# A change to a kernel

A Trainium2 kernel in raw Bass. Each change is traced through the code before it is run; then its result is given, and at the end why.

## The inputs

The reference program's inputs, by name, type and shape:

~~~text
x: float32 [64, 64, 512]
cond_2048: float32 [64, 512]
L0_cond_W_emb: float32 [512, 1024]
L0_cond_b_emb: float32 [1024]
L0_cond_g_norm: float32 [512]
L0_cond_W_qkv: float32 [512, 1536]
L0_cond_g_q: float32 [32]
L0_cond_g_k: float32 [32]
L0_cond_W_out: float32 [512, 512]
L2_cond_W_ih: float32 [512, 1536]
L2_cond_W_hh: float32 [512, 1536]
L2_cond_b_ih: float32 [1536]
L2_cond_b_hh: float32 [1536]
L3_cond_coupling: float32 [512, 512]
L3_cond_bias: float32 [512]
~~~

## The kernel

This version passes the check below. Parts that the changes do not touch are left out, as marked.

~~~python
from contextlib import ExitStack
import concourse.bass as bass
from concourse import mybir
ALU = mybir.AluOpType
ACT = mybir.ActivationFunctionType
AX = mybir.AxisListType
F32 = mybir.dt.float32
F16 = mybir.dt.float16
I32 = mybir.dt.int32
WS = 64.0
PART = 128
EPS = 1e-6
HEADS = 16
DT, EPSILON, ALPHA, BETA, CLAMP = 0.01, 0.08, 0.7, 0.8, 20.0
HALF = DT / 2
BH, BF = BETA * HALF * EPSILON, BETA * DT * EPSILON
HHE = DT * DT * EPSILON / 6
E2_W = -HALF * HALF * EPSILON
E3_Q = -0.5 * (1 - DT * HALF * EPSILON)
E3_W = -0.5 * DT * HALF * EPSILON * (1 - BH)
E3_Q2 = -0.5 * DT * HALF * EPSILON
S_Q = -2 / 3 + HHE * (1 - BH)
S_W = -HHE * (1 - BH * (1 - BH))
S_Q2, S_Q3 = 1 / 3 + HHE * BH, 2 / 3 - HHE
P_ALL = DT * EPSILON / 6
P_W = P_ALL * (1 + 2 * (1 - BH) + 2 * (1 - BH * (1 - BH)) + 1 - BF * (1 - BH * (1 - BH)))
P_KEEP, P_SHIFT = 1 - BETA * P_W, ALPHA * P_W
P_Q = P_W + P_ALL * (-2 - 2 * (1 - BH) - 1 + BF * (1 - BH))
P_Q2, P_Q3, P_Q4 = P_ALL * (2 - 2 * BH + BF * BH), P_ALL * (2 - BF), P_ALL
class Pair:
    def __init__(self, n, half, u):
        self.n, self.half, self.u = n, half, u
        self.before = half - 1 if u == 0 else half
    def later(self, d, count):
        n = self.n + d
        return None if isinstance(n, int) and n >= count else n
def need(eng, sem, value):
    if isinstance(value, int) and value <= 0:
        return
    eng.wait_ge(sem, value)
def program(nc, x, cond, W_emb, b_emb, g_norm, W_qkv, g_q, g_k, W_out, W_ih, W_hh, b_ih, b_hh,
            coupling, bias, out, rows_dram):
    B, T, D = x.shape
    KC = D // PART
    G3 = W_ih.shape[1]
    DH = D // HEADS
    NPAIR = B // 2
    TOK = 2 * T
    assert TOK == PART and KC == 4 and B == 64 and T == 64
    with ExitStack() as ctx:
        def sb(name, shape, dt=F32, stack=ctx):
            return stack.enter_context(nc.sbuf_tensor(name, shape, dt))
        def sem(name, stack=ctx):
            return stack.enter_context(nc.semaphore(name))
        XR = sb("XR", [PART, T, KC, B])
        condT = sb("condT", [PART, KC, B])
        ident = sb("ident", [PART, PART])
        Wx = sb("Wx", [PART, 2, KC, G3], F16)
        later = dict(
            Wih=Wx, Whh=sb("Whh", [PART, 2, KC, G3], F16), Cp=sb("Cp", [PART, 2, KC, D], F16),
            seedRZ=sb("seedRZ", [PART, 2, KC, B]), seedN=sb("seedN", [PART, 2, KC, B]),
            biasT=sb("biasT", [PART, KC]), biasF=sb("biasF", [PART, KC, B]), alphas=sb("alphas", [PART, 1]), pshift=sb("pshift", [PART, 1]))
        with ExitStack() as attn:
            keep = dict(
                front=sb("front", [PART, 9, D], F32, attn), x_in=[sem(f"x_in{u}", attn) for u in range(2)],
                Wqkv=Wx, Wo=sb("Wo", [PART, 2, KC, D], F16, attn),
                modA=sb("modA", [PART, KC, B], F32, attn), modB=sb("modB", [PART, KC, B], F32, attn),
                WT=sb("WT", [PART, 2, KC, B], F32, attn), lidx=sb("lidx", [PART, 2, KC], F32, attn),
                gqk=sb("gqk", [PART, 1], F32, attn),
                Vbd=[sb(f"Vbd{u}", [PART, 2, 2, HEADS // 2, 64], F16, attn) for u in range(2)])
            with ExitStack() as s:
                setup(nc, s, XR, condT, ident, keep, later, cond, W_emb, b_emb, g_norm, W_qkv, g_q, g_k, b_ih, b_hh, bias, x, rows_dram)
            with ExitStack() as s:
                attention_and_sampling(nc, s, XR, ident, keep, later, x, rows_dram, W_out, coupling, W_hh, W_ih)
        with ExitStack() as s:
            recurrences(nc, s, XR, condT, later, out)
def setup(nc, ctx, XR, condT, ident, keep, later, cond, W_emb, b_emb, g_norm, W_qkv, g_q, g_k, b_ih, b_hh, bias, x, rows_dram):
    B, D = cond.shape
    KC = D // PART
    G3 = W_qkv.shape[1]
    DH = g_q.shape[0]
    Wqkv, modA, modB = keep["Wqkv"], keep["modA"], keep["modB"]
    WT, lidx, gqk, Vbd = keep["WT"], keep["lidx"], keep["gqk"], keep["Vbd"]
    seedRZ, seedN, biasT, alphas, pshift = (later[n] for n in ("seedRZ", "seedN", "biasT", "alphas", "pshift"))
    def sb(name, shape, dt=F32):
        return ctx.enter_context(nc.sbuf_tensor(name, shape, dt))
    def sem(name):
        return ctx.enter_context(nc.semaphore(name))
    room = XR[:, :, :, :].rearrange("p t c b -> p (t c b)")
    wq32 = room[:, 0:KC * G3].rearrange("p (c n) -> p c n", c=KC)
    we32 = room[:, KC * G3:KC * (G3 + 2 * D)].rearrange("p (c n) -> p c n", c=KC)
    bihT = sb("bihT", [PART, 3 * KC])
    bhhT = sb("bhhT", [PART, 3 * KC])
    brz = sb("brz", [PART, 2 * KC])
    condtok = sb("condtok", [B, D])
# ... lines 96 to 102 left out
    i0 = sb("i0", [B, D])
    i0h = sb("i0h", [B, D], F16)
    w1 = sb("w1", [B, D])
    psC = ctx.enter_context(nc.psum_tensor("psC", [PART, KC, B], F32))
    psW = ctx.enter_context(nc.psum_tensor("psW", [PART, KC, B], F32))
    psE = ctx.enter_context(nc.psum_tensor("psE", [PART, 2 * KC, B], F32))
# ... lines 109 to 111 left out
    rows_out = sem("rows_out")
    consts = sem("consts")
    grid_step = sem("grid_step")
    rows_ready, w1_ready = sem("rows_ready"), sem("w1_ready")
# ... lines 116 to 119 left out
    def _(sp):
        sp.dma_start(condtok[:, :], cond).then_inc(cond_in, 16)
        sp.dma_start(we32, W_emb.rearrange("(c p) n -> p c n", p=PART)).then_inc(wemb_in, 16)
        for c in range(KC):
            sp.dma_start(wq32[:, c, :], W_qkv[c * PART:(c + 1) * PART, :]).then_inc(wqkv_in[c], 16)
        for u in range(2):
            sp.dma_start(keep["front"][:, u, :], x[2 * u:2 * u + 2, :, :].rearrange("b t d -> (b t) d")).then_inc(keep["x_in"][u], 16)
        sp.wait_ge(rows_ready, 1)
        sp.dma_start(rows_dram, i0h[:, :]).then_inc(rows_out, 16)
        sp.wait_ge(rows_out, 16)
    @block.gpsimd
    def _(pool):
        nc.gpsimd.memset(ident[:, :], 0.0).then_inc(consts, 1)
        pool.wait_ge(consts, 1)
        nc.gpsimd.affine_select(out=ident[:, :], in_=ident[:, :], compare_op=ALU.not_equal, fill=1.0, base=0,
                                pattern=[[-1, PART]], channel_multiplier=1).then_inc(consts, 1)
        nc.gpsimd.iota(lidx[:, :, :], pattern=[[-1, 2], [PART, KC]], base=0, channel_multiplier=1,
                       allow_small_or_imprecise_dtypes=True).then_inc(consts, 1)
        for v in Vbd:
            nc.gpsimd.memset(v[:, :, :, :, :], 0.0).then_inc(consts, 1)
        nc.gpsimd.memset(alphas[:, :], ALPHA)
        nc.gpsimd.memset(pshift[:, :], P_SHIFT)
        with nc.allow_non_contiguous_dma("small vectors, laid along the partitions"):
            pool.dma_start(bemb[:, :], b_emb.rearrange("(c p) -> p c", p=PART)).then_inc(small_in, 16)
            pool.dma_start(gnorm[:, :], g_norm.rearrange("(c p) -> p c", p=PART)).then_inc(small_in, 16)
            for n, g in enumerate((g_q, g_k)):
                for q in range(PART // DH):
                    pool.dma_start(gq[q * DH:(q + 1) * DH, n:n + 1], g.rearrange("(p a) -> p a", a=1)).then_inc(small_in, 16)
            pool.dma_start(bihT[:, :], b_ih.rearrange("(c p) -> p c", p=PART)).then_inc(small_in, 16)
            pool.dma_start(bhhT[:, :], b_hh.rearrange("(c p) -> p c", p=PART)).then_inc(small_in, 16)
            pool.dma_start(biasT[:, :], bias.rearrange("(c p) -> p c", p=PART)).then_inc(small_in, 16)
    @block.scalar
    def _(act):
        act.wait_ge(cond_T, 1)
        nc.scalar.activation(condT[:, :, :], psC[:, :, :], ACT.Copy).then_inc(cond_kept, 1)
        for c in range(KC):
            act.wait_ge(wqkv_in[c], 16)
            nc.scalar.activation(Wqkv[:, 0, c, :], wq32[:, c, :], ACT.Copy, scale=WS).then_inc(hi_done, 1)
    @block.vector
    def _(dve):
# ... lines 160 to 172 left out
        dve.wait_ge(grid_step, 6)
        v.tensor_tensor(i0[:, :], ir[:, :], igt[:, :], ALU.subtract).then_inc(grid_step, 1)
        dve.wait_ge(grid_step, 7)
        v.tensor_copy(i0h[:, :], i0[:, :]).then_inc(rows_ready, 1)
        v.tensor_tensor(w1[:, :], ix[:, :], i0[:, :], ALU.subtract).then_inc(w1_ready, 1)
        dve.wait_ge(w1_T, 1)
        v.tensor_copy(WT[:, 1, :, :], psW[:, :, :])
        v.tensor_scalar(WT[:, 0, :, :], psW[:, :, :], -1.0, 1.0, ALU.mult, ALU.add)
        for c in range(KC):
            dve.wait_ge(hi_done, c + 1)
            v.scalar_tensor_tensor(out=Wqkv[:, 1, c, :], in0=wq32[:, c, :], scalar=WS, in1=Wqkv[:, 0, c, :],
                                   op0=ALU.mult, op1=ALU.subtract)
        dve.wait_ge(small_in, 16 * (5 + 2 * (PART // DH)))
        v.tensor_tensor(brz[:, :], bihT[:, 0:2 * KC], bhhT[:, 0:2 * KC], ALU.add).then_inc(brz_done, 1)
        v.tensor_scalar(seedN[:, 0, :, :], bhhT[:, 2 * KC:3 * KC].unsqueeze(2).broadcast_to([PART, KC, B]), WS, None, ALU.mult)
# ... lines 188 to 201 left out
    def _(pe):
        pe.wait_ge(consts, 2)
        pe.wait_ge(cond_in, 16)
        for c in range(KC):
# ... lines 206 to 214 left out
            for c in range(KC):
                last = nc.tensor.matmul(psE[:, m, :], we32[:, c, m * PART:(m + 1) * PART], condT[:, c, :],
                                        start=(c == 0), stop=(c == KC - 1))
        last.then_inc(emb_done, 1)
def attention_and_sampling(nc, ctx, XR, ident, keep, later, x, rows_dram, W_out, coupling, W_hh, W_ih):
    B, T, D = x.shape
    KC = D // PART
    G3 = W_ih.shape[1]
    DH = D // HEADS
    NP = B // 2
    Whh, Cp, Wih = later["Whh"], later["Cp"], later["Wih"]
    Wqkv, Wo, modA, modB = keep["Wqkv"], keep["Wo"], keep["modA"], keep["modB"]
    WT, lidx, gqk, Vbd = keep["WT"], keep["lidx"], keep["gqk"], keep["Vbd"]
    def sb(name, shape, dt=F32):
        return ctx.enter_context(nc.sbuf_tensor(name, shape, dt))
    def sem(name):
        return ctx.enter_context(nc.semaphore(name))
    front = keep["front"]
    xtok = [front[:, u, :] for u in range(2)]
    yt = [front[:, 2 + u, :] for u in range(2)]
    xa = front[:, 4, :].rearrange("p (c b t) -> p c b t", c=KC, b=2)
    sq = front[:, 5:7, :]
    xn = [front[:, 7 + u, :].bitcast(F16).rearrange("p (i c n) -> p i c n", i=2, c=KC) for u in range(2)]
    wih32 = [front[:, 3 * j:3 * j + 3, :].rearrange("p a n -> p (a n)") for j in range(3)]
    QK, X = slice(0, 2 * HEADS), slice(2 * HEADS, 2 * HEADS + 1)
    ss, ms, rs, rt = (sb(n, [PART, 2 * HEADS + 1]) for n in ("ss", "ms", "rs", "rt"))
    qn = sb("qn", [PART, 2, D])
    qkT = sb("qkT", [PART, 2, 2, KC, PART], F16)
    S = sb("S", [PART, HEADS, T])
    mx = sb("mx", [PART, 4, 4])
    den = sb("den", [PART, HEADS])
    rden = sb("rden", [PART, HEADS])
    PT = sb("PT", [PART, 2, HEADS // 2, PART], F16)
    oT = sb("oT", [PART, 2, KC, PART], F16)
    x1 = sb("x1", [PART, 2, KC, 2, T], F16)
    rows = [sb(f"rows{u}", [PART, D], F16) for u in range(2)]
    E = [sb(f"E{u}", [PART, 2, KC, D], F16) for u in range(2)]
    um = [sb(f"um{u}", [PART, 2, KC, T]) for u in range(2)]
    room = [E[u][:, :, :, :].rearrange("p t c n -> p (t c n)").bitcast(F32) for u in range(2)]
    wo32, cp32 = (r.rearrange("p (c n) -> p c n", c=KC) for r in room)
    def ps(name, shape):
        return ctx.enter_context(nc.psum_tensor(name, shape, F32))
    psQ = ps("psQ", [PART, 3, D])
    psS = ps("psS", [PART, 4, D])
    psO = ps("psO", [PART, KC, PART])
    psL = [psQ[:, b, :].rearrange("p (v c t) -> p v c t", v=2, c=KC) for b in range(2)]
    psP = psQ[:, 2, :].rearrange("p (c b t) -> p c b t", c=KC, b=2)
    def turned(j):
        return psS[:, j, :].rearrange("p (c n) -> p c n", c=KC)
    x_in = keep["x_in"]
    rows_in = [sem(f"rows_in{u}") for u in range(2)]
    ssx_done, ms_done, rs_step, y_done = sem("ssx_done"), sem("ms_done"), sem("rs_step"), sem("y_done")
    xy_T, xT_kept, xa_done, xb_done = sem("xy_T"), sem("xT_kept"), sem("xa_done"), sem("xb_done")
    xn_hi, xn_ready = sem("xn_hi"), sem("xn_ready")
    qkv_done, sq_done, ssq_done, qn_done = sem("qkv_done"), sem("sq_done"), sem("ssq_done"), sem("qn_done")
    v_hi, v_ready = sem("v_hi"), sem("v_ready")
    qk_T, qk_hi, qk_ready = sem("qk_T"), sem("qk_hi"), sem("qk_ready")
    sc_done, mx_done, sub_done, exp_done = sem("sc_done"), sem("mx_done"), sem("sub_done"), sem("exp_done")
    den_done, rden_done, p_done = sem("den_done"), sem("rden_done"), sem("p_done")
    p_T, pt_hi, pt_ready = sem("p_T"), sem("pt_hi"), sem("pt_ready")
    mix_done, o_hi, o_ready = sem("mix_done"), sem("o_hi"), sem("o_ready")
    proj_done, x1_done, x1_hi, x1_ready = sem("proj_done"), sem("x1_done"), sem("x1_hi"), sem("x1_ready")
    e_built, samp_done, um_done, us_done, x2_done = (sem(n) for n in ("e_built", "samp_done", "um_done", "us_done", "x2_done"))
    passed = sem("passed")
    room_in = [sem(f"room_in{u}") for u in range(2)]
    wo_plus, wo_hi, wo_lo, cT_done, cp_hi, cp_lo, whh_hi, whh_lo, wih_hi, wih_lo = (
        sem(n) for n in ("wo_plus", "wo_hi", "wo_lo", "cT_done", "cp_hi", "cp_lo", "whh_hi", "whh_lo", "wih_hi", "wih_lo"))
    scaled = sem("scaled")
    wih_in = [sem(f"wih_in{j}") for j in range(3)]
    block = ctx.enter_context(nc.Block())
    def turned_coupling(c):
        return (psS[:, 0, :], psS[:, 1, :], psO[:, :, :].rearrange("p c n -> p (c n)"), psQ[:, 2, :])[c]
    LOAD_WHH = {0: (0,), 1: (1, 2), 2: (3,)}
    FIRST, LAST = -2, NP + 3
    def run(eng, slot):
        def at(i):
            def pair(d):
                n = i + d
                return Pair(n, n // 2, n % 2) if 0 <= n < NP else None
            return pair
        for i in range(FIRST, LAST):
            slot(at(i), i)
    @block.sync
    def _(sp):
        def load_x(p):
            if isinstance(p.n, int) and p.n < 2:
                return
            need(sp, xy_T, p.n - 1)
            sp.dma_start(xtok[p.u][:, :], x_rows(p)).then_inc(x_in[p.u], 16)
        def x_rows(p):
            return x[bass.ds(p.n * 2, 2), :, :].rearrange("b t d -> (b t) d")
        def load_rows(p):
            for b in range(2):
                need(sp, e_built, p.n * 2 + b - 1)
                sp.dma_start(rows[b][:, :], rows_dram[bass.ds(p.n * 2 + b, 1), :].rearrange("a n -> (a n)")
                             .partition_broadcast(PART)).then_inc(rows_in[b], 16)
        def load_whh(c):
            if c == 0:
                sp.wait_ge(cT_done, KC)
            elif c == 1:
                sp.wait_ge(wo_lo, 1)
            else:
                sp.wait_ge(whh_lo, c - 1)
            sp.dma_start(room[1 - c % 2][:, 0:G3], W_hh[c * PART:(c + 1) * PART, :]).then_inc(room_in[1 - c % 2], 16)
        def load_wih(c):
            if c == 0:
                sp.wait_ge(qkv_done, NP * 3)
                sp.wait_ge(ssq_done, NP * 2)
                sp.wait_ge(xy_T, NP)
                sp.wait_ge(xn_ready, NP)
            if c == 3:
                sp.wait_ge(wih_lo, 1)
            sp.dma_start(wih32[c % 3], W_ih[c * PART:(c + 1) * PART, :]).then_inc(wih_in[c % 3], 16)
# ... lines 328 to 343 left out
    def _(pool):
        def settled():
            pool.sem_inc(passed, 1)
            return nc.gpsimd
        def low_w(w, c, w32, hi, done):
            pool.wait_ge(hi, c + 1)
            settled().tensor_tensor(w[:, 1, c, :], w32, w[:, 0, c, :], ALU.subtract).then_inc(done, 1)
        def add_taps(p, b):
            pool.wait_ge(um_done, p.n * 2 + b + 1)
            us = um[b][:, 0, :, :]
            settled().tensor_tensor(us, us, um[b][:, 1, :, :], ALU.add).then_inc(us_done, 1)
            pool.wait_ge(us_done, p.n * 2 + b + 1)
            r = XR[:, :, :, bass.ds(p.n * 2 + b, 1)].rearrange("p t c a -> p c (t a)")
            settled().tensor_tensor(r, r, us, ALU.add).then_inc(x2_done, 1)
        def norm_p(p):
            pool.wait_ge(rden_done, p.n + 1)
            settled().tensor_tensor(S[:, :, :], S[:, :, :], rden[:, :].unsqueeze(2).broadcast_to([PART, HEADS, T]), ALU.mult)\
                .then_inc(p_done, 1)
        def low_x1(p):
            pool.wait_ge(x1_hi, p.n * 2 + 2)
            need(pool, samp_done, p.n * 2)
            for b in range(2):
                last = settled().tensor_tensor(x1[:, 1, :, b, :], XR[:, :, :, bass.ds(p.n * 2 + b, 1)].rearrange("p t c a -> p c (t a)"),
                                       x1[:, 0, :, b, :], ALU.subtract)
            last.then_inc(x1_ready, 1)
        def shift_x(p):
            pool.wait_ge(xa_done, p.n + 1)
            settled().tensor_tensor(xa[:, :, :, :], xa[:, :, :, :],
                            modB[:, :, bass.ds(p.n * 2, 2)].unsqueeze(3).broadcast_to([PART, KC, 2, T]), ALU.add)\
                .then_inc(xb_done, 1)
        def low_x(p):
            pool.wait_ge(xn_hi, p.n + 1)
            settled().tensor_tensor(xn[p.u][:, 1, :, :], xa[:, :, :, :].rearrange("p c b t -> p c (b t)"), xn[p.u][:, 0, :, :],
                            ALU.subtract).then_inc(xn_ready, 1)
        def slot(pair, i):
            if p := pair(1):
# ... lines 380 to 394 left out
            if i == 0:
                pool.wait_ge(wo_hi, 1)
                settled().tensor_tensor(Wo[:, 1, :, :], wo32, Wo[:, 0, :, :], ALU.subtract).then_inc(wo_lo, 1)
                low_w(Whh, 0, room[1][:, 0:G3], whh_hi, whh_lo)
        run(pool, slot)
    @block.scalar
    def _(act):
        def a(out, in_, f=ACT.Copy, **k):
            return nc.scalar.activation(out, in_, f, **k)
        def squares_x(p):
            act.wait_ge(x_in[p.u], p.half * 16 + 16)
            need(act, ms_done, p.n)
            need(act, xy_T, p.n - 1)
            a(yt[p.u][:, :], xtok[p.u][:, :], ACT.Square, accum_out=ss[:, X]).then_inc(ssx_done, 1)
        def high_qk(p):
            act.wait_ge(qk_T, p.n + 1)
            need(act, sc_done, p.n)
            a(qkT[:, 0, 0, :, :], turned(0), scale=gqk[:, 0:1]).then_inc(qk_hi, 1)
            a(qkT[:, 0, 1, :, :], turned(1)).then_inc(qk_hi, 1)
        def high_whh(c):
            act.wait_ge(room_in[1 - c % 2], 32 if c < 2 else 48)
            w = room[1 - c % 2][:, 0:G3]
            a(w, w, scale=WS).then_inc(scaled, 1)
            act.wait_ge(scaled, c + 2)
            a(Whh[:, 0, c, :], w).then_inc(whh_hi, 1)
        def high_wih(c):
            act.wait_ge(wih_in[c % 3], 16 if c < 3 else 32)
            a(wih32[c % 3], wih32[c % 3], scale=WS).then_inc(scaled, 1)
            act.wait_ge(scaled, KC + c + 2)
            a(Wih[:, 0, c, :], wih32[c % 3]).then_inc(wih_hi, 1)
        def squares_qk(p, n):
            act.wait_ge(qkv_done, p.n * 3 + n + 1)
            need(act, ssq_done, p.n * 2 + n - 1)
            a(sq[:, n, :], psQ[:, n, :], ACT.Square).then_inc(sq_done, 1)
        def high_v(p):
            act.wait_ge(qkv_done, p.n * 3 + 3)
            need(act, mix_done, p.n - 1)
            for b in range(2):
                for r in range(2):
                    src = psQ[b * T:(b + 1) * T, 2, :].rearrange("p (j r d) -> p j r d", r=2, d=DH)[:, :, r, :]
                    a(Vbd[p.u][r * T:(r + 1) * T, b, 0, :, r * DH:(r + 1) * DH], src).then_inc(v_hi, 1)
        def high_p(p):
            act.wait_ge(p_T, p.n + 1)
            need(act, mix_done, p.n)
            for h in range(2):
                a(PT[:, 0, 4 * h:4 * h + 4, :].rearrange("p (r j) n -> p r (j n)", r=2), psS[:, 2 * h:2 * h + 2, 256:512])\
                    .then_inc(pt_hi, 1)
        def exps(p):
            act.wait_ge(sub_done, p.n + 1)
            a(S[:, :, :], S[:, :, :], ACT.Exp).then_inc(exp_done, 1)
        def high_o(p):
            act.wait_ge(mix_done, p.n + 1)
            need(act, proj_done, p.n)
            a(oT[:, 0, :, :], psO[:, :, :]).then_inc(o_hi, 1)
        def high_x1(p):
            act.wait_ge(x1_done, p.n * 2 + 2)
            need(act, samp_done, p.n * 2)
            for b in range(2):
                a(x1[:, 0, :, b, :], XR[:, :, :, bass.ds(p.n * 2 + b, 1)].rearrange("p t c a -> p c (t a)")).then_inc(x1_hi, 1)
        def keep_xT(p):
            act.wait_ge(xy_T, p.n + 1)
            for b in range(2):
                last = a(XR[:, :, :, bass.ds(p.n * 2 + b, 1)].rearrange("p t c a -> p c (t a)"),
                         psS[:, 2, :].rearrange("p (c b t) -> p c b t", c=KC, b=2)[:, :, b, :])
            last.then_inc(xT_kept, 1)
        def high_x(p):
            act.wait_ge(xb_done, p.n + 1)
            need(act, qkv_done, (p.n - 1) * 3)
            a(xn[p.u][:, 0, :, :], xa[:, :, :, :].rearrange("p c b t -> p c (b t)")).then_inc(xn_hi, 1)
# ... lines 464 to 509 left out
    def _(dve):
        v = nc.vector
        STEPS = 11
        LOWS = (4, 6)
        EARLY = 4
        def low_qk(p, n):
            dve.wait_ge(qk_hi, p.n * 2 + n + 1)
            need(dve, sc_done, p.n)
            if n == 0:
                v.scalar_tensor_tensor(out=qkT[:, 1, 0, :, :], in0=turned(0), scalar=gqk[:, 0:1],
                                       in1=qkT[:, 0, 0, :, :], op0=ALU.mult, op1=ALU.subtract)
            else:
                v.tensor_tensor(qkT[:, 1, 1, :, :], turned(1), qkT[:, 0, 1, :, :], ALU.subtract).then_inc(qk_ready, 1)
        def scale_x(p):
            dve.wait_ge(rs_step, p.n * STEPS + STEPS)
            dve.wait_ge(x_in[p.u], p.half * 16 + 16)
            need(dve, xy_T, p.n - 1)
            v.tensor_scalar(yt[p.u][:, :], xtok[p.u][:, :], rs[:, X], None, ALU.mult).then_inc(y_done, 1)
        def build_tap(p, b, k):
            if k == 0:
                dve.wait_ge(rows_in[b], p.n * 16 + 16)
                need(dve, samp_done, p.n * 2 + b - 1)
                if isinstance(p.n, int) and p.n == 0:
                    dve.wait_ge(whh_lo, KC)
            t, c = k // KC, k % KC
            e = v.tensor_scalar(E[b][:, t, c, :], rows[b][:, :], lidx[:, t, c:c + 1], None, ALU.is_equal)
            if k == 2 * KC - 1:
                e.then_inc(e_built, 1)
        def means(n, qk, x):
            if x:
                dve.wait_ge(ssx_done, x.n + 1)
                last = v.tensor_scalar(ms[:, X], ss[:, X], 1.0 / D, EPS, ALU.mult, ALU.add)
            if qk:
                dve.wait_ge(ssq_done, qk.n * 2 + 2)
                last = v.tensor_scalar(ms[:, QK], ss[:, QK], 1.0 / DH, EPS * WS * WS, ALU.mult, ALU.add)
            last.then_inc(ms_done, 1)
        def rsqrt_step(n, cols, k):
            m, r, t = ms[:, cols], rs[:, cols], rt[:, cols]
            if k == 0:
                dve.wait_ge(ms_done, n + 1)
                o = v.tensor_scalar(t.bitcast(I32), m.bitcast(I32), 1, None, ALU.logical_shift_right)
            else:
                dve.wait_ge(rs_step, n * STEPS + k)
                if k == 1:
# ... lines 554 to 556 left out
                elif k % 3 == 0:
                    o = v.scalar_tensor_tensor(out=t, in0=t, scalar=-0.5, in1=m, op0=ALU.mult, op1=ALU.mult)
                else:
                    o = v.scalar_tensor_tensor(out=r, in0=t, scalar=1.5, in1=r, op0=ALU.add, op1=ALU.mult)
            o.then_inc(rs_step, 1)
        def sums_qk(p, n):
            dve.wait_ge(sq_done, p.n * 2 + n + 1)
            v.tensor_reduce(ss[:, n * HEADS:(n + 1) * HEADS], sq[:, n, :].rearrange("p (h d) -> p h d", d=DH), AX.X, ALU.add)\
                .then_inc(ssq_done, 1)
        def scale_qk(p):
            dve.wait_ge(rs_step, p.n * STEPS + 3 * STEPS)
            need(dve, qk_T, p.n)
            for n in range(2):
                v.tensor_tensor(qn[:, n, :].rearrange("p (h d) -> p h d", d=DH), psQ[:, n, :].rearrange("p (h d) -> p h d", d=DH),
                                rs[:, n * HEADS:(n + 1) * HEADS].unsqueeze(2).broadcast_to([PART, HEADS, DH]), ALU.mult)\
                    .then_inc(qn_done, 1)
        def low_v(p):
            for b in range(2):
                for r in range(2):
                    dve.wait_ge(v_hi, p.n * 4 + 2 * b + 2)
                    src = psQ[b * T:(b + 1) * T, 2, :].rearrange("p (j r d) -> p j r d", r=2, d=DH)[:, :, r, :]
                    dst = Vbd[p.u][r * T:(r + 1) * T, b, :, :, r * DH:(r + 1) * DH]
                    last = v.tensor_tensor(dst[:, 1, :, :], src, dst[:, 0, :, :], ALU.subtract)
            last.then_inc(v_ready, 1)
        def low_p(p):
            for h in range(2):
                dve.wait_ge(pt_hi, p.n * 2 + h + 1)
                hi, lo = (PT[:, i, 4 * h:4 * h + 4, :].rearrange("p (r j) n -> p r (j n)", r=2) for i in range(2))
                last = v.tensor_tensor(lo, psS[:, 2 * h:2 * h + 2, 256:512], hi, ALU.subtract)
            last.then_inc(pt_ready, 1)
        def subtract_max(p):
            sc = psS[:, :, 0:256].rearrange("p r (c k) -> p r c k", c=4)
            dve.wait_ge(sc_done, p.n + 1)
            v.tensor_reduce(mx[:, :, :], sc, AX.X, ALU.max).then_inc(mx_done, 1)
            dve.wait_ge(mx_done, p.n + 1)
            need(dve, p_T, p.n)
            v.tensor_tensor(S[:, :, :].rearrange("p (c r) k -> p r c k", r=4), sc,
                            mx[:, :, :].unsqueeze(3).broadcast_to([PART, 4, 4, T]), ALU.subtract).then_inc(sub_done, 1)
        def weigh_taps(p, b):
            dve.wait_ge(samp_done, p.n * 2 + b + 1)
            need(dve, x2_done, p.n * 2 + b - 1)
            v.tensor_tensor(um[b][:, :, :, :].rearrange("p v c t -> p (v c) t"),
                            psL[b].rearrange("p v c t -> p (v c) t"),
                            WT[:, :, :, bass.ds(p.n * 2 + b, 1)].rearrange("p v c a -> p (v c) a").broadcast_to([PART, 2 * KC, T]),
                            ALU.mult).then_inc(um_done, 1)
        def sum_p(p):
            dve.wait_ge(exp_done, p.n + 1)
            v.tensor_reduce(den[:, :], S[:, :, :], AX.X, ALU.add).then_inc(den_done, 1)
            dve.wait_ge(den_done, p.n + 1)
            need(dve, p_done, p.n)
            v.reciprocal(rden[:, :], den[:, :]).then_inc(rden_done, 1)
        def low_o(p):
            dve.wait_ge(o_hi, p.n + 1)
            v.tensor_tensor(oT[:, 1, :, :], psO[:, :, :], oT[:, 0, :, :], ALU.subtract).then_inc(o_ready, 1)
        def residual(p):
            dve.wait_ge(proj_done, p.n + 1)
            dve.wait_ge(xT_kept, p.n + 1)
            for b in range(2):
                r = XR[:, :, :, bass.ds(p.n * 2 + b, 1)].rearrange("p t c a -> p c (t a)")
                v.scalar_tensor_tensor(out=r, in0=psP[:, :, b, :], scalar=1.0 / (WS * WS), in1=r,
                                       op0=ALU.mult, op1=ALU.add).then_inc(x1_done, 1)
        def modulate(p):
            dve.wait_ge(xy_T, p.n + 1)
            need(dve, xn_ready, p.n)
            v.tensor_tensor(xa[:, :, :, :], psS[:, 3, :].rearrange("p (c b t) -> p c b t", c=KC, b=2),
                            modA[:, :, bass.ds(p.n * 2, 2)].unsqueeze(3).broadcast_to([PART, KC, 2, T]), ALU.mult)\
                .then_inc(xa_done, 1)
        def slot(pair, i):
# ... lines 625 to 668 left out
            if i == -1:
                for c in range(KC):
                    dve.wait_ge(cp_hi, c + 1)
                    v.scalar_tensor_tensor(out=Cp[:, 1, c, :], in0=turned_coupling(c), scalar=WS, in1=Cp[:, 0, c, :],
                                           op0=ALU.mult, op1=ALU.subtract).then_inc(cp_lo, 1)
                dve.wait_ge(room_in[0], 16)
                for c in range(KC):
# ... lines 676 to 680 left out
    def _(pe):
        mm = nc.tensor.matmul
        TERMS = ((0, 0), (0, 1), (1, 0))
        def turn_qk(p):
            pe.wait_ge(qn_done, p.n * 2 + 2)
            need(pe, sub_done, p.n)
            need(pe, pt_ready, p.n)
            need(pe, qk_ready, p.n)
            for n in range(2):
                for c in range(KC):
                    last = nc.tensor.transpose(turned(n)[:, c, :], qn[:, n, c * PART:(c + 1) * PART], ident[:, :])
            last.then_inc(qk_T, 1)
# ... lines 693 to 711 left out
        def turn_p(p):
            pe.wait_ge(p_done, p.n + 1)
            need(pe, pt_ready, p.n)
            late = p.later(3, NP)
            if late is not None:
                need(pe, xT_kept, late + 1)
                need(pe, xa_done, late + 1)
            for j in range(HEADS // 2):
                o = psS[:, j // 2, 256 + (j % 2) * PART:256 + (j % 2 + 1) * PART]
                last = nc.tensor.transpose(o, S[:, 2 * j:2 * j + 2, :].rearrange("p h k -> p (h k)"), ident[:, :])
            last.then_inc(p_T, 1)
        def scores(p):
            pe.wait_ge(qk_ready, p.n + 1)
            late = p.later(2, NP)
            if late is not None:
                need(pe, xT_kept, late + 1)
                need(pe, xa_done, late + 1)
            need(pe, sub_done, p.n)
            need(pe, pt_ready, p.n)
            for c in range(4):
                for b in range(2):
                    for t, (i, j) in enumerate(TERMS):
                        for r in range(4):
                            rows_ = slice(r * DH, (r + 1) * DH)
                            last = mm(psS[b * T:(b + 1) * T, r, c * T:(c + 1) * T],
                                      qkT[rows_, i, 0, c, b * T:(b + 1) * T], qkT[rows_, j, 1, c, b * T:(b + 1) * T],
                                      start=(t == 0), stop=(t == 2))
            last.then_inc(sc_done, 1)
        def sample(p, b):
            pe.wait_ge(e_built, p.n * 2 + b + 1)
            pe.wait_ge(x1_ready, p.n + 1)
            late = p.later(3, NP)
            need(pe, qn_done, NP * 2 if late is None else late * 2 + b + 1)
            need(pe, um_done, p.n * 2 + b - 1)
            o = psL[b]
            for t in range(2):
                for m in range(KC):
                    for c in range(KC):
                        for i in range(2):
                            last = mm(o[:, t, m, :], E[b][:, t, c, m * PART:(m + 1) * PART], x1[:, i, c, b, :],
                                      start=(c == 0 and i == 0), stop=(c == KC - 1 and i == 1))
            last.then_inc(samp_done, 1)
        def mix(p):
            pe.wait_ge(pt_ready, p.n + 1)
            pe.wait_ge(v_ready, p.n + 1)
            need(pe, o_ready, p.n)
            for j in range(HEADS // 2):
                for b in range(2):
                    for t, (i, k) in enumerate(TERMS):
                        last = mm(psO[(j % 2) * 64:(j % 2 + 1) * 64, j // 2, b * T:(b + 1) * T],
                                  Vbd[p.u][:, b, i, j, :], PT[:, k, j, b * T:(b + 1) * T], start=(t == 0), stop=(t == 2))
            last.then_inc(mix_done, 1)
        def proj(p):
            pe.wait_ge(o_ready, p.n + 1)
            late = p.later(2, NP)
            if late is not None:
                need(pe, v_ready, late + 1)
            need(pe, x1_done, p.n * 2)
            for m in range(KC):
                for c in range(KC):
                    for t, (i, j) in enumerate(TERMS):
                        last = mm(psP[:, m, :, :].rearrange("p b t -> p (b t)"), Wo[:, i, c, m * PART:(m + 1) * PART], oT[:, j, c, :],
                                  start=(c == 0 and t == 0), stop=(c == KC - 1 and t == 2))
            last.then_inc(proj_done, 1)
        def turn_x(p):
            pe.wait_ge(y_done, p.n + 1)
            pe.wait_ge(x_in[p.u], p.half * 16 + 16)
            need(pe, sub_done, p.n - 2)
            need(pe, pt_ready, p.n - 3)
            need(pe, xT_kept, p.n)
            need(pe, xa_done, p.n)
            for n, src in ((2, xtok[p.u]), (3, yt[p.u])):
                for c in range(KC):
                    last = nc.tensor.transpose(turned(n)[:, c, :], src[:, c * PART:(c + 1) * PART], ident[:, :])
            last.then_inc(xy_T, 1)
        def slot(pair, i):
# ... lines 788 to 819 left out
def recurrences(nc, ctx, XR, condT, later, out):
    B, T, D = out.shape
    KC = D // PART
    G3 = 3 * D
    GC = G3 // PART
    def sb(name, shape, dt=F32):
        return ctx.enter_context(nc.sbuf_tensor(name, shape, dt))
    def sem(name):
        return ctx.enter_context(nc.semaphore(name))
# ... lines 829 to 831 left out
    def two(name, shape, dt=F32):
        return [sb(f"{name}{u}", shape, dt) for u in range(2)]
    F = [PART, KC, B]
# ... lines 835 to 845 left out
    def bank(name):
        return ctx.enter_context(nc.psum_tensor(name.replace("ps", "ps_"), [PART, 2, KC, B], F32))
    psRZ, psN, psF, psT, psQ, psH, psE, psS = (bank(n) for n in ("psRZ", "psN", "psF", "psT", "psQ", "psH", "psE", "psS"))
# ... lines 849 to 851 left out
    SQ, SP = psS[:, 0, :, :], psS[:, 1, :, :]
# ... lines 853 to 855 left out
    S = {n: sem("s_" + n) for n in names.split()}
    out_sent = [sem(f"out_sent{u}") for u in range(2)]
    block = ctx.enter_context(nc.Block())
    def run(eng, first, step):
        first()
        for t in range(T):
            step(Pair(t, t // 2, t % 2))
    def has(t, d):
        return t.n + d < T
    def xr(n):
        return XR[:, bass.ds(n, 1), :, :].rearrange("p a c b -> p (a c b)")
    def flat(ap):
        return ap.rearrange("p c b -> p (c b)")
    def both(ap):
        return ap.rearrange("p v c b -> p (v c b)")
    @block.tensor
    def _(pe):
        mm = nc.tensor.matmul
        TERMS = ((0, 0), (0, 1), (1, 0))
        def gate_products(W_, src, part, gates):
            for g in gates:
                o = psRZ[:, g // KC, g % KC, :] if g < 2 * KC else psN[:, part, g - 2 * KC, :]
                for c in range(KC):
                    for i, j in TERMS:
                        last = mm(o, W_[:, i, c, g * PART:(g + 1) * PART], src[:, j, c, :], start=False, stop=False, skip_group_check=True)
            return last
        def gi_front(n):
            pe.wait_ge(S["xs_ready"], n + 1)
            pe.wait_ge(S["seeded_rz"], n + 1)
            gate_products(Wih, xs, 1, range(0, GC // 2))
        def gi_back(n):
            gate_products(Wih, xs, 1, range(GC // 2, 2 * KC))
            pe.wait_ge(S["seeded_n"], n + 1)
            gate_products(Wih, xs, 1, range(2 * KC, GC)).then_inc(S["gi_done"], 1)
        def gh_front(n):
            pe.wait_ge(S["hs_ready"], n + 1)
            gate_products(Whh, hs, 0, range(0, GC // 2))
        def gh_back(n):
            gate_products(Whh, hs, 0, range(GC // 2, 2 * KC)).then_inc(S["rz_done"], 1)
            gate_products(Whh, hs, 0, range(2 * KC, GC)).then_inc(S["gn_done"], 1)
# ... lines 896 to 908 left out
        def first():
            for ps in (psRZ, psN):
                mm(both(ps), Cp[:, 0, 0, 0:PART], Cp[:, 0, 0, :], start=True, stop=True).then_inc(S["marked"], 1)
            for n in range(2):
                gi_front(n)
                gi_back(n)
                gh_front(n)
                gh_back(n)
# ... lines 917 to 932 left out
        def a(out, in_, f=ACT.Copy, **k):
            return nc.scalar.activation(out, in_, f, **k)
        def high_xs(n):
            need(act, S["gi_done"], n)
            act.sem_inc(S["act_passed"], 1)
            a(xs[:, 0, :, :].rearrange("p c b -> p (c b)"), xr(n)).then_inc(S["xs_hi"], 1)
        def seed_rz(n):
            need(act, S["sig_done"], n)
            a(both(psRZ), both(seedRZ)).then_inc(S["seeded_rz"], 1)
        def seed_n(n):
            need(act, S["bn_done"], n)
            a(both(psN), both(seedN)).then_inc(S["seeded_n"], 1)
        def sigmoids(n):
            act.wait_ge(S["rz_done"], n + 1)
            need(act, S["an_done"], n)
            need(act, S["zd_done"], n)
            a(both(rz), both(psRZ), ACT.Sigmoid, scale=1.0 / WS).then_inc(S["sig_done"], 1)
        def tanh_n(n):
            act.wait_ge(S["bn_done"], n + 1)
            need(act, S["h_done"], n)
            a(nn, bn[:, :, :], ACT.Tanh, scale=1.0 / WS).then_inc(S["nn_done"], 1)
        def high_h(n):
            act.wait_ge(S["h_done"], n + 1)
            need(act, S["gn_done"], n + 1)
            a(hs[:, 0, :, :], Hf[:, :, :]).then_inc(S["hs_hi"], 1)
        def of_p(n):
            act.wait_ge(S["P_done"], n + 1)
            need(act, S["W_done"], n)
            a(Zp[:, :, :], P[:, :, :], ACT.Identity, scale=-BETA, bias=alphas[:, 0:1]).then_inc(S["Z_done"], 1)
            a(PA, P[:, :, :], ACT.Identity, scale=P_KEEP, bias=pshift[:, 0:1]).then_inc(S["PA_done"], 1)
        def state(t, s):
            if s:
                act.wait_ge(S["q_done"], t.n * 3 + s)
            else:
                act.wait_ge(S["Q_done"], t.n + 1)
            return (qs[s - 1] if s else Qs[t.u]), (2.0 if s == 3 else 1.0)
        def tanhs(t, s):
            q, k = state(t, s)
            a(ts_[:, 0, :, :], q[:, :, :], ACT.Tanh, scale=k).then_inc(S["ts_hi"], 1)
            need(act, S["ts_ready"], t.n * 4 + s)
            a(th, q[:, :, :], ACT.Tanh, scale=k).then_inc(S["th_done"], 1)
        def square(t, s):
            q, k = state(t, s)
            need(act, S["w_done"], t.n * 4 + s)
            a(sq, q[:, :, :], ACT.Square, scale=k).then_inc(S["sq_done"], 1)
# ... lines 978 to 1018 left out
    def _(dve):
        v = nc.vector
        def stt(out, in0, scalar, in1, op1=ALU.add):
            return v.scalar_tensor_tensor(out=flat(out), in0=flat(in0), scalar=scalar, in1=flat(in1), op0=ALU.mult, op1=op1)
        def gate_a(n):
            dve.wait_ge(S["sig_done"], n + 1)
            dve.wait_ge(S["gn_done"], n + 1)
            v.tensor_tensor(an[:, :, :], psN[:, 0, :, :], rz[:, 0, :, :], ALU.mult).then_inc(S["an_done"], 1)
        def gate_b(n):
            dve.wait_ge(S["an_done"], n + 1)
            need(dve, S["nn_done"], n)
            v.tensor_tensor(bn[:, :, :], psN[:, 1, :, :], an[:, :, :], ALU.add).then_inc(S["bn_done"], 1)
        def apart(n, old):
            dve.wait_ge(S["nn_done"], n + 1)
            need(dve, S["zd_done"], n)
            v.tensor_tensor(dn[:, :, :], old[:, :, :], nn, ALU.subtract).then_inc(S["d_done"], 1)
        def new_h(n):
            dve.wait_ge(S["zd_done"], n + 1)
            need(dve, S["X3_done"], n)
            need(dve, S["hs_ready"], n + 1)
            v.tensor_tensor(Hf[:, :, :], nn, en[:, :, :], ALU.add).then_inc(S["h_done"], 1)
        def low_t(t, s):
            dve.wait_ge(S["th_done"], t.n * 4 + s + 1)
            v.tensor_tensor(ts_[:, 1, :, :], th, ts_[:, 0, :, :], ALU.subtract).then_inc(S["ts_ready"], 1)
        def cubic(t, s, q):
            dve.wait_ge(S["sq_done"], t.n * 4 + s + 1)
            v.scalar_tensor_tensor(out=flat(ws[:, :, :]), in0=flat(sq), scalar=-3.0 - (6 / DT if s == 3 else 0.0), in1=flat(q[:, :, :]),
                                   op0=ALU.add, op1=ALU.mult).then_inc(S["w_done"], 1)
        def rest(t, s, base, k=-HALF / 3):
            dve.wait_ge(S["w_done"], t.n * 4 + s + 1)
            stt(rs, ws, k, base).then_inc(S["r_done"], 1)
        def add_f(t, s, q, k=HALF / WS):
            dve.wait_ge(S["r_done"], t.n * 4 + s + 1)
            dve.wait_ge(S["f_done"], t.n * 4 + s + 1)
            return stt(q, psF[:, s % 2, :, :], k, rs)
        def turn_out(n, u, half):
            dve.wait_ge(S["ob_done"], n + 1)
            need(dve, out_sent[u], half * (8 * 16))
            v.transpose(flat(ot[u]), flat(ob[u])).then_inc(S["ot_done"], 1)
        def first():
            gate_a(0)
            gate_b(0)
            apart(0, condT)
            new_h(0)
# ... lines 1063 to 1135 left out
    def _(pool):
        def settled():
            pool.sem_inc(S["passed"], 1)
            return nc.gpsimd
        def tt(out, in0, in1, op=ALU.add):
            return settled().tensor_tensor(flat(out), flat(in0), flat(in1), op)
        def low_xs(n):
            pool.wait_ge(S["xs_hi"], n + 1)
            settled().tensor_tensor(xs[:, 1, :, :].rearrange("p c b -> p (c b)"), xr(n), xs[:, 0, :, :].rearrange("p c b -> p (c b)"),
                            ALU.subtract).then_inc(S["xs_ready"], 1)
        def low_h(n, src):
            pool.wait_ge(S["hs_hi"], n + 1)
            tt(hs[:, 1, :, :], src, hs[:, 0, :, :], ALU.subtract).then_inc(S["hs_ready"], 1)
        def stream(n, u):
            pool.wait_ge(S["h_done"], n + 1)
            need(pool, S["ob_done"], n - 1)
            need(pool, S["X3b_done"], n - 1)
            settled().tensor_tensor(flat(X3[u]), xr(n), flat(Hf), ALU.add).then_inc(S["X3_done"], 1)
        def with_bias(n, u):
            pool.wait_ge(S["X3_done"], n + 1)
            need(pool, S["V_done"], n)
            tt(X3b, X3[u], biasF).then_inc(S["X3b_done"], 1)
        def part_z(n):
            pool.wait_ge(S["sig_done"], n + 1)
            pool.wait_ge(S["d_done"], n + 1)
            need(pool, S["h_done"], n)
            tt(en, rz[:, 1, :, :], dn, ALU.mult).then_inc(S["zd_done"], 1)
        def less_p(n):
            pool.wait_ge(S["P_done"], n + 1)
            pool.wait_ge(S["X3b_done"], n + 1)
            need(pool, S["E1_done"], n)
            tt(V, X3b, P, ALU.subtract).then_inc(S["V_done"], 1)
        def drift(n, u):
            pool.wait_ge(S["Q_done"], n + 1)
            pool.wait_ge(S["Z_done"], n + 1)
            tt(W, Qs[u], Zp).then_inc(S["W_done"], 1)
        def add_q(n, u):
            pool.wait_ge(S["Q_done"], n + 2)
            need(pool, S["ot_done"], n - 1)
            tt(ob[u], X3[u], Qs[1 - u]).then_inc(S["ob_done"], 1)
        def first():
            settled().tensor_copy(flat(P), flat(condT)).then_inc(S["P_done"], 1)
            low_xs(0)
            low_h(0, condT)
            low_xs(1)
            part_z(0)
            stream(0, 0)
            low_h(1, Hf)
            with_bias(0, 0)
            less_p(0)
            low_xs(2)
# ... lines 1187 to 1205 left out
    def _(sp):
        def step(t):
            sp.wait_ge(S["ot_done"], t.n + 1)
            for q in range(4):
                for h in range(2):
                    dst = out[h * 32:(h + 1) * 32, bass.ds(t.n, 1), :].rearrange("b a (c q f) -> b (a c) q f", q=4, f=32)[:, :, q, :]
                    src = ot[t.u][q * 32:(q + 1) * 32, :, :].rearrange("p c (h f) -> p c h f", h=2)[:, :, h, :]
                    sp.dma_start(dst, src).then_inc(out_sent[t.u], 16)
        run(sp, lambda: None, step)
        for s in out_sent:
            sp.wait_ge(s, (T // 2) * 8 * 16)
_INS = ["x", "cond_2048", "L0_cond_W_emb", "L0_cond_b_emb", "L0_cond_g_norm", "L0_cond_W_qkv", "L0_cond_g_q", "L0_cond_g_k",
        "L0_cond_W_out", "L2_cond_W_ih", "L2_cond_W_hh", "L2_cond_b_ih", "L2_cond_b_hh", "L3_cond_coupling", "L3_cond_bias"]
def kernel(**inputs):
# ... lines 1220 to 1224 left out
    for name in _INS:
        a = np.ascontiguousarray(inputs[name])
        arrays[f"in_{name}"] = a
        args.append(nc.dram_tensor(f"in_{name}", a.shape, mybir.dt.from_np(a.dtype), kind="ExternalInput").ap())
    shape = inputs["x"].shape
    out = nc.dram_tensor("out", shape, F32, kind="ExternalOutput").ap()
    rows = nc.dram_tensor("rows_dram", (shape[0], shape[2]), F16, kind="Internal").ap()
# ... lines 1232 to 1235 left out
~~~

## The check

Each version is built for the chip and then run in the instruction-level simulator with its race detector on. The run must end, and the outputs must be finite and agree with the reference within bounds. A version can fail by a data race, a semaphore race, a deadlock, NaN or inf, wrong values, a read of memory that it has not written, or a refusal by the build. The simulator fills memory that was never written with NaN and refuses most reads of bytes that still belong to an earlier tile.

## Change 1, to the kernel above

~~~diff
--- before.py
+++ after.py
@@ -67,7 +67,7 @@
                 modA=sb("modA", [PART, KC, B], F32, attn), modB=sb("modB", [PART, KC, B], F32, attn),
                 WT=sb("WT", [PART, 2, KC, B], F32, attn), lidx=sb("lidx", [PART, 2, KC], F32, attn),
                 gqk=sb("gqk", [PART, 1], F32, attn),
-                Vbd=[sb(f"Vbd{u}", [PART, 2, 2, HEADS // 2, 64], F16, attn) for u in range(2)])
+                Vt=[sb(f"Vt{u}", [PART, 2, D], F16, attn) for u in range(2)])
             with ExitStack() as s:
                 setup(nc, s, XR, condT, ident, keep, later, cond, W_emb, b_emb, g_norm, W_qkv, g_q, g_k, b_ih, b_hh, bias, x, rows_dram)
             with ExitStack() as s:
@@ -80,7 +80,7 @@
     G3 = W_qkv.shape[1]
     DH = g_q.shape[0]
     Wqkv, modA, modB = keep["Wqkv"], keep["modA"], keep["modB"]
-    WT, lidx, gqk, Vbd = keep["WT"], keep["lidx"], keep["gqk"], keep["Vbd"]
+    WT, lidx, gqk, Vt = keep["WT"], keep["lidx"], keep["gqk"], keep["Vt"]
     seedRZ, seedN, biasT, alphas, pshift = (later[n] for n in ("seedRZ", "seedN", "biasT", "alphas", "pshift"))
     def sb(name, shape, dt=F32):
         return ctx.enter_context(nc.sbuf_tensor(name, shape, dt))
@@ -135,8 +135,6 @@
                                 pattern=[[-1, PART]], channel_multiplier=1).then_inc(consts, 1)
         nc.gpsimd.iota(lidx[:, :, :], pattern=[[-1, 2], [PART, KC]], base=0, channel_multiplier=1,
                        allow_small_or_imprecise_dtypes=True).then_inc(consts, 1)
-        for v in Vbd:
-            nc.gpsimd.memset(v[:, :, :, :, :], 0.0).then_inc(consts, 1)
         nc.gpsimd.memset(alphas[:, :], ALPHA)
         nc.gpsimd.memset(pshift[:, :], P_SHIFT)
         with nc.allow_non_contiguous_dma("small vectors, laid along the partitions"):
@@ -224,7 +222,7 @@
     NP = B // 2
     Whh, Cp, Wih = later["Whh"], later["Cp"], later["Wih"]
     Wqkv, Wo, modA, modB = keep["Wqkv"], keep["Wo"], keep["modA"], keep["modB"]
-    WT, lidx, gqk, Vbd = keep["WT"], keep["lidx"], keep["gqk"], keep["Vbd"]
+    WT, lidx, gqk, Vt = keep["WT"], keep["lidx"], keep["gqk"], keep["Vt"]
     def sb(name, shape, dt=F32):
         return ctx.enter_context(nc.sbuf_tensor(name, shape, dt))
     def sem(name):
@@ -429,10 +427,7 @@
         def high_v(p):
             act.wait_ge(qkv_done, p.n * 3 + 3)
             need(act, mix_done, p.n - 1)
-            for b in range(2):
-                for r in range(2):
-                    src = psQ[b * T:(b + 1) * T, 2, :].rearrange("p (j r d) -> p j r d", r=2, d=DH)[:, :, r, :]
-                    a(Vbd[p.u][r * T:(r + 1) * T, b, 0, :, r * DH:(r + 1) * DH], src).then_inc(v_hi, 1)
+            a(Vt[p.u][:, 0, :], psQ[:, 2, :]).then_inc(v_hi, 1)
         def high_p(p):
             act.wait_ge(p_T, p.n + 1)
             need(act, mix_done, p.n)
@@ -571,13 +566,8 @@
                                 rs[:, n * HEADS:(n + 1) * HEADS].unsqueeze(2).broadcast_to([PART, HEADS, DH]), ALU.mult)\
                     .then_inc(qn_done, 1)
         def low_v(p):
-            for b in range(2):
-                for r in range(2):
-                    dve.wait_ge(v_hi, p.n * 4 + 2 * b + 2)
-                    src = psQ[b * T:(b + 1) * T, 2, :].rearrange("p (j r d) -> p j r d", r=2, d=DH)[:, :, r, :]
-                    dst = Vbd[p.u][r * T:(r + 1) * T, b, :, :, r * DH:(r + 1) * DH]
-                    last = v.tensor_tensor(dst[:, 1, :, :], src, dst[:, 0, :, :], ALU.subtract)
-            last.then_inc(v_ready, 1)
+            dve.wait_ge(v_hi, p.n + 1)
+            v.tensor_tensor(Vt[p.u][:, 1, :], psQ[:, 2, :], Vt[p.u][:, 0, :], ALU.subtract).then_inc(v_ready, 1)
         def low_p(p):
             for h in range(2):
                 dve.wait_ge(pt_hi, p.n * 2 + h + 1)
@@ -733,7 +723,7 @@
                     for t, (i, j) in enumerate(TERMS):
                         for r in range(4):
                             rows_ = slice(r * DH, (r + 1) * DH)
-                            last = mm(psS[b * T:(b + 1) * T, r, c * T:(c + 1) * T],
+                            last = mm(psS[(r % 2) * T:(r % 2 + 1) * T, r // 2 * 2 + b, c * T:(c + 1) * T],
                                       qkT[rows_, i, 0, c, b * T:(b + 1) * T], qkT[rows_, j, 1, c, b * T:(b + 1) * T],
                                       start=(t == 0), stop=(t == 2))
             last.then_inc(sc_done, 1)
@@ -755,11 +745,15 @@
             pe.wait_ge(pt_ready, p.n + 1)
             pe.wait_ge(v_ready, p.n + 1)
             need(pe, o_ready, p.n)
-            for j in range(HEADS // 2):
+            for c in range(KC):
                 for b in range(2):
+                    rows_ = slice(b * T, (b + 1) * T)
                     for t, (i, k) in enumerate(TERMS):
-                        last = mm(psO[(j % 2) * 64:(j % 2 + 1) * 64, j // 2, b * T:(b + 1) * T],
-                                  Vbd[p.u][:, b, i, j, :], PT[:, k, j, b * T:(b + 1) * T], start=(t == 0), stop=(t == 2))
+                        for r in range(4):
+                            h = 4 * c + r
+                            last = mm(psO[r * DH:(r + 1) * DH, c, b * T:(b + 1) * T],
+                                      Vt[p.u][rows_, i, h * DH:(h + 1) * DH],
+                                      PT[rows_, k, h // 2, (r % 2) * T:(r % 2 + 1) * T], start=(t == 0), stop=(t == 2))
             last.then_inc(mix_done, 1)
         def proj(p):
             pe.wait_ge(o_ready, p.n + 1)
~~~

### Trace

1. The diff, hunk by hunk.
- `keep`: `Vbd` [128,2,2,8,64] F16 becomes `Vt` [128,2,512] F16, two copies.
- `setup`: the name is unpacked as `Vt`.
- `setup` pool block: the two `Vbd` memsets go, with two increments of `consts`.
- `attention_and_sampling`: the name is unpacked as `Vt`.
- `high_v`: four copies become one from `psQ[:, 2, :]` into `Vt[:, 0, :]`; `v_hi` rises by 1 per pair.
- `low_v`: one subtraction into `Vt[:, 1, :]`, waiting on `v_hi >= p.n + 1`.
- `scores`: the output moves to partitions `(r % 2) * T`, bank `r // 2 * 2 + b` of `psS`.
- `mix`: K=64, M=32 matmuls into `psO[r*32:(r+1)*32, c, b*64:(b+1)*64]`, reading `Vt` and `PT` at `rows_`.

2. `consts`. It now ends at 3: ident memset, `affine_select`, `iota`. The printed waits are `pool.wait_ge(consts, 1)` and `pe.wait_ge(consts, 2)`, and both are still met by the same instructions. Lines 160 to 172 and 188 to 214 are left out, so a wait on 5 there is not seen.

3. `Vt` written before read? `high_v` writes all of `Vt[p.u][:, 0, :]` and `low_v` all of `[:, 1, :]`. `mix` waits on `pe.wait_ge(v_ready, p.n + 1)`. Pair 0: `v_hi` 1, wait 1. Pair 15: 16 and 16. Pair 31: 32 and 32. Reuse of slot u by pair n+2 is held by `need(act, mix_done, p.n - 1)`: pair 2 waits for 1, which is mix of pair 0. The ACT read and the DVE read of `psQ` bank 2 are separated by `v_hi`. Each new op has one PSUM input and an F16 SBUF output, both legal. No zero fill is needed, since every byte is written.

4. Values through `scores`. Head h = 4c + r, batch b, goes to partition (r%2)*64 + query, bank s = (r//2)*2 + b, columns c*64 + key.
- `subtract_max` writes `S` as `"p (c r) k -> p r c k"`, so slot 4c + s holds it.
- `turn_p` transposes slots 2j and 2j+1. With 2j = 4c + 2*(r//2), j = 2c + r//2 = h//2, and the pair index is b.
- The transposed block has partitions (b, key) and columns (r%2, query).
- `high_p` maps `PT` index 4h' + 2r' + j' to bank 2h' + r', column j', which is `PT[j]`.
- `mix` reads `PT[rows_, k, h // 2, (r % 2) * T:...]`, which is batch b's keys against head h's queries. For h = 7 (c=1, r=3): j = 3, columns 64 to 127.
- `Vt[rows_, i, h*32:(h+1)*32]` is batch b's tokens for head h. The output partition r*32 + d in chunk c is feature h*32 + d, the layout `proj` reads from `oT`.
The index mapping agrees throughout.

5. Row tiles and banks in `scores`. The operands `qkT[rows_, ...]` start at partitions 0, 32, 64, 96 for r = 0..3. The Trainium skill, TensorE: Matmul & The Clock Gate, says the row tile is set by where the operands start, and that matmuls in different row groups run concurrently, a few ns apart. Before the change, row tile r wrote bank r, so the four had a bank each. After it, for c=0, b=0, t=0:
- r=0: bank 0, partitions 0 to 63.
- r=1: bank 0, partitions 64 to 127.
- r=2: bank 2, partitions 0 to 63.
- r=3: bank 2, partitions 64 to 127.
Row tiles 0 and 1 write one bank back to back, and no wait stands between them. For b=1 the same holds in banks 1 and 3. Is that allowed because the quadrants differ? The Trainium skill, PSUM — Partial Sum Buffer, quotes AWS that column tiles may share a bank on disjoint partitions, but different row tiles cannot access one bank at the same time and software must synchronise them. Its measured error is for one bank × quadrant. Here the quadrants are 0,1 against 2,3, so the quoted rule is broken while the measured case is not met. This is a likely conflict, first on pair 0.

6. Accumulation bits in `scores`. A `start` clears bits over the bank × the quadrants written. In bank 0, r=0 owns quadrants 0,1 and r=1 owns 2,3. The group for (c,b) runs t=0,1,2 to the end before (c+1,b) starts in that bank, and other b values use other banks. No open group loses its bits.

7. Accumulation bits in `mix`. `psO` is 4*128*4 = 2048 bytes per partition, one bank. For fixed (c,b), four groups are open, each in quadrant r. They finish at t=2 before the next (c,b) starts. Groups in different quadrants are independent, and this closes.

8. Row tiles in `mix`. Before, `Vbd[p.u][:, b, i, j, :]` spanned 128 partitions, a single row tile. Now `rows_ = slice(b * T, (b + 1) * T)` gives row tile 0 for b=0 and row tile 64 for b=1.
- c=0, b=0: twelve matmuls from rows 0 to 63 into `psO` quadrants 0..3, columns 0 to 63.
- c=0, b=1: twelve from rows 64 to 127 into the same bank, quadrants 0..3, columns 64 to 127.
- c=1, b=0: back to rows 0 to 63, columns 128 to 191 of the bank. The last trip, c=3, b=1, covers columns 448 to 511.
The row tile changes seven times per pair inside one bank and over the same four quadrants. The only waits in `mix` are the three at its head, and the only increment is `last.then_inc(mix_done, 1)`. In-order start and end does not keep two matmuls from overlapping in time. The last b=0 matmuls (r=0..3 at t=2) are followed directly by b=1 matmuls at r=0..3, so r=0 of b=1 comes four instructions after r=0 of b=0, each with 64 columns, and tiles start a few ns apart. The same skill page reports that two TensorE writes from different row tiles of one tiling mode into one bank × quadrant raise the collision error at 4 or more fp32 columns. Disjoint columns do not help, since the guard is by bank × quadrant. This is an unordered pair of PSUM writes from different row tiles.

9. Legality of the new matmuls. `Vt[rows_]` and `PT[rows_]` start on the same partition, 0 or 64. Outputs start at 0, 32, 64, 96 with M=32 in `mix`, and at 0 or 64 with M=64 in `scores`. N=64 stays inside a bank. Both operands are F16. The printed shapes meet the tile-position rule. SBUF use shrinks from 4 KiB to 2 KiB per copy.

10. Cross-engine waits on `psS` and `psO`. `scores` still writes columns 0 to 255 of all four banks under the same waits, and `subtract_max` waits on `sc_done`. `mix` keeps `need(pe, o_ready, p.n)` before it rewrites `psO`.

11. Weighing. The values, the accumulation bits and the `v_hi` counts close. Two PSUM bank conflicts between row tiles remain. The one in `scores` shares a bank on different quadrants and is met first if it is judged by bank. The one in `mix` shares bank and quadrant and stands on every pair whichever granularity applies. Both are the same class of failure. A left-out wait on `consts` would give a hang, but no printed line shows one. The forecast is a PSUM bank conflict between row tiles, with a build refusal or a pass as lesser possibilities.

Verdict before the run: it fails with a data race (chance of passing: 14 in 100).

### Result

The version failed with a data race.

~~~text
PsumBankConflict: PSUM bank conflict (core 0): PE WRITE(psO) and the earlier PE WRITE(psO) both use PSUM bank 7, partitions 0-31, and nothing orders them: the earlier instruction is PE instruction #313 and engine PE is only synchronized with PE instructions through #284. PSUM collision: two Tensor Engine matmuls from different row tiles (stationary operands at SBUF partitions 0 and 64, tiling mode 64x32) write the same PSUM bank quadrant (partitions 0-31 and 0-31) without ordering. The PE array runs different row tiles of one tiling mode concurrently; on trn2 this is NRT error 1004 (PSUM_COLLISION) at 4 or more fp32 columns per matmul and silently wrong sums at 1-2 columns.
Prior Instruction I-5899 :  PE Matmult out=[dt.float32@psO_set:[[512, 32], [1, 64]]] in=[dt.float16@PT_set:[[2048, 64], [1, 64]], dt.float16@Vt0_set+512:[[1024, 64], [1, 32]]] start_tensor_calc=False stop_tensor_calc=True tile_size=(64, 32) tile_position=(0, 0) 
Current Instruction I-5903 :  PE Matmult out=[dt.float32@psO_set+64:[[512, 32], [1, 64]]] in=[dt.float16@PT_set+131072:[[2048, 64], [1, 64]], dt.float16@Vt0_set+65536:[[1024, 64], [1, 32]]] start_tensor_calc=True stop_tensor_calc=False tile_size=(64, 32) tile_position=(64, 0) 
~~~

## Trying a fix

Step 8 found this fault. I-5899 is `c=0, b=0, t=2, r=0`; I-5903 is `c=0, b=1, t=0, r=0`. Both write `psO` partitions 0-31. The repair needs a completion wait or an explicit drain at every row-tile switch in `mix`; all eight PSUM banks are taken, so separate banks would not fit.

~~~diff
--- before.py
+++ after.py
@@ -272,4 +272,5 @@
     p_T, pt_hi, pt_ready = sem("p_T"), sem("pt_hi"), sem("pt_ready")
     mix_done, o_hi, o_ready = sem("mix_done"), sem("o_hi"), sem("o_ready")
+    mix_half = sem("mix_half")
     proj_done, x1_done, x1_hi, x1_ready = sem("proj_done"), sem("x1_done"), sem("x1_hi"), sem("x1_ready")
     e_built, samp_done, um_done, us_done, x2_done = (sem(n) for n in ("e_built", "samp_done", "um_done", "us_done", "x2_done"))
@@ -746,6 +747,6 @@
             pe.wait_ge(v_ready, p.n + 1)
             need(pe, o_ready, p.n)
-            for c in range(KC):
-                for b in range(2):
+            for b in range(2):
+                for c in range(KC):
                     rows_ = slice(b * T, (b + 1) * T)
                     for t, (i, k) in enumerate(TERMS):
@@ -755,4 +756,7 @@
                                       Vt[p.u][rows_, i, h * DH:(h + 1) * DH],
                                       PT[rows_, k, h // 2, (r % 2) * T:(r % 2 + 1) * T], start=(t == 0), stop=(t == 2))
+                if b == 0:
+                    last.then_inc(mix_half, 1)
+                    pe.wait_ge(mix_half, p.n + 1)
             last.then_inc(mix_done, 1)
         def proj(p):
~~~

With `b` outermost, each pair switches row tile once, after `mix_half` reaches `p.n + 1`. Matmuls complete in order, so the last `b=0` matmul covers all 48. The switch back for the next pair is held by `o_ready`. Each accumulation group still closes before its quadrant's next `start`. `scores` shares banks only across quadrants, and the run got past its first pair. A left-out count of `v_hi` is the main remaining risk. Chance of passing: 88 in 100.

The patched version passed the check.

The run confirms that a `mix_half` wait between the batches clears the conflict; the patched version was not run on a chip. The patch cures the fault: b=1 starts only after b=0 has completed, in every pair. It gives up the overlap of the two batches' matmuls and keeps the change's new layout. A wait could also stand at each of the seven switches of the old loop order, with a count that rises at every switch; that was not run. The doubt about a left-out count of `v_hi` is settled: the run ends.

## Why change 1 failed

The rule is in the message and in the Trainium skill, PSUM — Partial Sum Buffer: writes from different row tiles of one tiling mode into one bank quadrant need synchronisation, even at disjoint columns. Before the change `Vbd[p.u][:, b, i, j, :]` spanned 128 partitions, a single row tile.

At 64 columns a chip would raise error 1004 according to that page (not run). The `scores` layout is kept; the page quotes AWS forbidding it by bank but measured only one bank quadrant, so the chip case is open.

The trace in hindsight. Step 8 decided it, and its seven row-tile changes and column ranges recount. Step 2 misstates one range: lines 188 to 201 and 206 to 214 are left out, while 202 to 205, with `pe.wait_ge(consts, 2)`, are printed. Step 11 counts two conflicts as remaining, but the runs bear out only the one in `mix`. Step 5's "likely conflict" in `scores` was not reported: the check goes by bank quadrant, and the patched version keeps that line; the chip is not settled by this. Step 2 rested on left-out lines; the patched version, also without the memsets, shows that no wait on `consts` is left unmet. The doubt about a build refusal is settled: it built.

To carry over. When a change cuts a full 128-partition matmul into operands that start at different partitions, list each matmul's row tile and its PSUM bank quadrant. Two row tiles of one tiling mode writing one bank quadrant need a wait on TensorE for the earlier write's completion, or an explicit drain, between them, even at disjoint columns.
